# A change to a kernel

A Trainium2 kernel in raw Bass. Each change is traced through the code before it is run; then its result is given, and at the end why.

## The inputs

The reference program's inputs, by name, type and shape:

~~~text
x: float32 [6250, 256]
src: int32 [200000]
dst: int32 [200000]
edge_type_8: int32 [200000]
edge_weight: float32 [200000]
L0_gnn_W6: float32 [256, 256]
L0_gnn_b6: float32 [256]
L0_gnn_W7: float32 [256, 256]
L0_gnn_b7: float32 [256]
L0_gnn_Wp: float32 [256, 256]
L0_gnn_bp: float32 [256]
L0_mix_Wq: float32 [256, 256]
L0_mix_Wkv: float32 [512, 256]
L0_mix_Wproj: float32 [256, 256]
L0_mix_bproj: float32 [256]
L0_ffn_W_fx: float32 [256, 512]
L0_ffn_b_fx: float32 [512]
L0_ffn_W_x: float32 [256, 512]
L0_ffn_b_x: float32 [512]
L0_ffn_W_slice: float32 [64, 64]
L0_ffn_b_slice: float32 [64]
L0_ffn_W_q: float32 [64, 64]
L0_ffn_W_k: float32 [64, 64]
L0_ffn_W_v: float32 [64, 64]
L0_ffn_W_out: float32 [512, 256]
L0_ffn_b_out: float32 [256]
L0_ffn_temperature: float32 [1, 8, 1, 1]
L1_gnn_weight: float32 [8, 256, 256]
L1_gnn_bias: float32 [256]
L1_mix_t: float32 [4]
L1_mix_w_qkv: float32 [256, 384]
L1_mix_mem_kv: float32 [2, 4, 32, 4]
L1_mix_w_out: float32 [128, 256]
L1_mix_b_out: float32 [256]
L1_mix_g_out: float32 [256]
L1_mix_g_pre: float32 [256]
L1_ffn_Wr: float32 [256, 8]
L1_ffn_br: float32 [8]
L1_ffn_W1: float32 [8, 256, 512]
L1_ffn_b1: float32 [8, 512]
L1_ffn_W2: float32 [8, 512, 256]
L1_ffn_b2: float32 [8, 256]
L1_ffn_gamma: float32 [256]
L1_ffn_beta: float32 [256]
~~~

## The kernel

This version passes the check below. Parts that the changes do not touch are left out, as marked.

~~~python
import math
from contextlib import ExitStack
import concourse.bass as bass
from concourse import mybir
F32 = mybir.dt.float32
I32 = mybir.dt.int32
ALU = mybir.AluOpType
ACT = mybir.ActivationFunctionType
AX = mybir.AxisListType.X
P = 128
ds = bass.ds
LN_EPS = 1e-05
# ... lines 13 to 19 stand in the diff
    def link(self, ins):
        self.n += 1
        ins.then_inc(self.sem, 1)
        self.eng.wait_ge(self.sem, self.base + self.n)
def gps_layers(nc, a, dram, out):
    N, D = a["x"].shape
    E = a["src"].shape[0]
    H = D // P
    NT = -(-N // P)
    NPAD = NT * P
    TAIL = N - (NT - 1) * P
# ... lines 31 to 38 stand in the diff
    INNER = a["L0_ffn_W_fx"].shape[1]
    G = a["L0_ffn_W_slice"].shape[1]
    FH = INNER // G
    HID = a["L1_mix_w_out"].shape[0]
# ... lines 43 to 49 left out
    assert D == 256 and G == 64 and HID == P and 0 < JTAIL <= J
    ctx = ExitStack()
    with ctx:
        def sb(name, shape, dt=F32):
            return ctx.enter_context(nc.sbuf_tensor(name, shape, dt))
        def dma_sem(name):
            return ctx.enter_context(nc.semaphore(name))
        in_use = []
        def sem(name):
            held = nc.semaphore(name)
            in_use.append((held, held.__enter__()))
            return in_use[-1][1]
# ... lines 62 to 70 left out
        ACC = sb("ACC", [P, NB * D])
        BIG = sb("BIG", [P, max(4 * J, NB * P, 6144)])
        pair_idx = sb("pair_idx", [P, QB * P], I32)
        pair_lo = sb("pair_lo", [P, QB * P])
        norm = sb("norm", [P, QB * P])
        AR = sb("AR", [P, 6144 + 8 * 512])
# ... lines 77 to 85 stand in the diff
        brow = sb("brow", [1, 2048])
        pair_off = brow[:, 0:QB * P].bitcast(I32)
        iota = sb("iota", [P, P])
        ident = sb("ident", [P, P])
# ... lines 90 to 92 left out
        bcol = sb("bcol", [P, NB])
        qcol = sb("qcol", [P, QB])
        eps_ln = sb("eps_ln", [P, 1])
        eps_norm = sb("eps_norm", [P, 1])
# ... lines 97 to 102 left out
        bank = [ctx.enter_context(nc.psum_tensor(f"bank{k}", [P, 512], F32)) for k in range(8)]
        vec = nc.vector
        pe = nc.tensor
        act = nc.scalar
        def tile_of(X, t):
            return X[:, ds(t * D, D)]
        x_in, tail_clear, made = dma_sem("x_in"), sem("tail_clear"), sem("constants_made")
        with nc.Block() as block:
# ... lines 111 to 118 left out
            def _(dve):
# ... lines 120 to 123 left out
                vec.memset(eps_norm[:, :], NORM_EPS)
                vec.memset(ACC[:, :], 0.0)
            @block.gpsimd
            def _(pool):
                pool.iota(iota[:, :], pattern=[[1, P]], base=0, channel_multiplier=0,
                          allow_small_or_imprecise_dtypes=True)
                pool.iota(bcol[:, :], pattern=[[1, NB]], base=0, channel_multiplier=0,
                          allow_small_or_imprecise_dtypes=True)
                pool.iota(qcol[:, :], pattern=[[P, QB]], base=0, channel_multiplier=1,
# ... lines 133 to 146 left out
        src_i = ACC[:, 0:J].bitcast(I32)
        dst_i = ACC[:, J:2 * J].bitcast(I32)
        typ_i = ACC[:, 2 * J:3 * J].bitcast(I32)
        hi_i = ACC[:, 3 * J:4 * J].bitcast(I32)
        w_f = ACC[:, 4 * J:5 * J]
        hi = [TT[:, 1024:1024 + J], ACC[:, 6 * J:7 * J]]
        rec = BIG[:, 0:4 * J].rearrange("p (j f) -> p j f", f=4)
        padded, edges_in, rec_src, fields, rec_out, edge_chain = (
            sem("pad_set"), dma_sem("edges_in"), sem("dst_field"), sem("fields"), dma_sem("rec_out"), sem("edge_chain"))
        with nc.Block() as block:
# ... lines 157 to 161 left out
            def _(sp):
                sp.wait_ge(padded, 4)
                for v, n in ((src_i, "src"), (dst_i, "dst"), (typ_i, "edge_type_8"), (w_f, "edge_weight")):
                    e = a[n]
                    for lo, hi_ in ((0, 112), (112, P - 1)):
                        sp.dma_start(v[lo:hi_, :], e[lo * J:hi_ * J].rearrange("(p j) -> p j", j=J)).then_inc(edges_in, 16)
                    sp.dma_start(v[P - 1:P, 0:JTAIL], e[(P - 1) * J:E].rearrange("(p j) -> p j", p=1)).then_inc(edges_in, 16)
                sp.wait_ge(fields, 2)
                sp.dma_start(dram["rec"].rearrange("(p j) f -> p (j f)", p=P), BIG[:, 0:4 * J]).then_inc(rec_out, 16)
                sp.wait_ge(rec_out, 16)
            @block.scalar
            def _(s):
                s.wait_ge(edges_in, 12 * 16)
                act.copy(rec[:, :, 2], w_f).then_inc(fields, 1)
            @block.vector
            def _(dve):
                c = Chain(dve, edge_chain)
# ... lines 179 to 185 left out
        cnt, tot, base = (small[:, k * 64:k * 64 + NB] for k in range(3))
        mask = ACC[:, 0:J].bitcast(I32)
# ... lines 188 to 191 left out
        start = [sb("start0", [P, NB]), sb("start1", [P, NB])]
        end = [sb("end0", [P, NB]), sb("end1", [P, NB])]
        class Rank:
# ... lines 195 to 197 left out
            def on_vector(self, dve):
                key, chain, sums, places = self.key, self.chain, self.sums, pos_f[self.key]
                vec.memset(scan1, 1.0)
                with dve.Fori(0, NB) as b:
                    vec.tensor_scalar(maskf, hi[key], bcol[:, ds(b, 1)], None, ALU.is_equal, ALU.add,
                                      accum_out=cnt[:, ds(b, 1)]).then_inc(chain, 1)
# ... lines 204 to 207 left out
                c.link(vec.tensor_copy(tot, sums[:, 64:64 + NB]))
                c.link(vec.tensor_tensor_scan(end[key][:, :], ones[:, 0:NB], tot, 0.0, ALU.mult, ALU.add))
                c.link(vec.tensor_tensor(start[key][:, :], end[key][:, :], tot, ALU.subtract))
                c.link(vec.tensor_tensor(base, start[key][:, :], sums[:, 0:NB], ALU.add))
                c.link(vec.tensor_scalar(base, base, -1.0, None, ALU.add))
                c.link(vec.memset(places, 0.0))
                c0 = NB + c.n
                with dve.Fori(0, NB) as b:
                    c = Chain(dve, chain, c0 + b * 3)
                    c.link(vec.tensor_scalar(mask, hi[key], bcol[:, ds(b, 1)], None, ALU.is_equal))
                    c.link(vec.tensor_tensor_scan(scan, scan1, mask, base[:, ds(b, 1)], ALU.mult, ALU.add))
                    dve.nop(nofuse=True)
                    c.link(vec.copy_predicated(places, mask, scan))
            def on_tensor(self, t):
                t.wait_ge(self.counted, 1)
                t.wait_ge(self.chain, NB)
                pe.matmul(self.sums[:, 0:NB], tri[:, :], cnt, start=True, stop=True)
                pe.matmul(self.sums[:, 64:64 + NB], ones[:, :], cnt, start=True, stop=True).then_inc(self.bases, 1)
        STAGES, STAGED = 3, 8
        TURN = STAGES * STAGED
        TURNS = J // TURN
        PLACED = 5
        placed_rec = ACC[:, 0:PLACED * J].rearrange("p (j f) -> p j f", f=PLACED)
        place_field = ACC[:, 0:PLACED * J].bitcast(I32).rearrange("p (j f) -> p j f", f=PLACED)[:, :, 4]
        stage_buf = sb("stage_buf", [P, TURN * PLACED])
        stage_int = stage_buf[:, :].bitcast(I32)
        stage_loaded, records_put = ([dma_sem(f"{n}{g}") for g in range(STAGES)] for n in ("stage_loaded", "records_put"))
        turns_put = [0]
        def put_records(pool, until):
            table = dram["placed_rec"]
            def load(g, T_, n=STAGED):
                pool.nop(nofuse=True)
                pool.dma_start(stage_buf[:, g * STAGED * PLACED:(g * STAGED + n) * PLACED],
                               table[:, ds((T_ * TURN + g * STAGED) * PLACED, n * PLACED)]).then_inc(stage_loaded[g], 16)
# ... lines 242 to 249 left out
            def turn_of(T_, more=True):
                for g in range(STAGES):
                    put_stage(g, T_)
                    if g == 0:
                        if not (isinstance(T_, int) and T_ == 0):
                            pool.wait_ge(records_put[2], T_ * STAGED * 16)
                            load(2, T_)
                    elif more:
                        pool.wait_ge(records_put[g - 1], (T_ + 1) * STAGED * 16)
                        load(g - 1, T_ + 1)
            T0 = turns_put[0]
            last = until > TURNS
            stop = min(until, TURNS - 1)
            turns_put[0] = max(stop, 1)
            if T0 == 0:
                for g in range(STAGES):
                    load(g, 0)
                turn_of(0, TURNS > 1)
                T0 = 1
            if stop > T0:
                with pool.Fori(0, stop - T0) as i:
                    turn_of(i + T0)
            if last:
                if TURNS > 1:
                    turn_of(TURNS - 1, False)
                left = J - TURNS * TURN
                for g in range(-(-left // STAGED)):
                    n = min(STAGED, left - g * STAGED)
                    pool.wait_ge(records_put[g], TURNS * STAGED * 16)
                    load(g, TURNS, n)
                    put_stage(g, TURNS, n)
                for g in range(STAGES):
                    n = TURNS * STAGED + max(0, min(STAGED, left - g * STAGED))
# ... lines 283 to 285 left out
        lo_c = [parts[:, k * CB * P:k * CB * P + CB * P] for k in (0, 1)]
        hi_c = [parts[:, k * CB * P:k * CB * P + CB * P] for k in (2, 3)]
        w_c = parts[:, 4 * CB * P:5 * CB * P]
        int_a = ACC[:, 5 * CB * P:6 * CB * P].bitcast(I32)
        int_b = ACC[:, 6 * CB * P:7 * CB * P].bitcast(I32)
        degs = [small[:, 192:192 + NB], sb("deg_in_cols", [P, NB])[:, :]]
# ... lines 292 to 298 left out
        SC = J // RING
        SREST = J - SC * RING
        DEEP = 4
        with nc.Block() as block:
            @block.vector
            def _(dve):
# ... lines 305 to 307 left out
                for k in range(CB):
                    n = min(P, J - k * P)
                    dve.wait_ge(cr_tr, k + 1)
                    c0 = slice(k * P, k * P + n)
                    vec.tensor_copy(lo_c[0][:, c0], bank[0][:, 0:n])
                    vec.tensor_copy(lo_c[1][:, c0], bank[0][:, P:P + n])
                    vec.tensor_copy(w_c[:, c0], bank[0][:, 2 * P:2 * P + n]).then_inc(cr_cp, 1)
                dve.wait_ge(cr_cp, CB)
                c = Chain(dve, dg_ch)
                for k in (0, 1):
                    c.link(vec.tensor_copy(int_a[:, 0:J], lo_c[k][:, 0:J]))
                    c.link(vec.tensor_scalar(int_b[:, 0:J], int_a[:, 0:J], 7, None, ALU.arith_shift_right))
                    c.link(vec.tensor_copy(hi_c[k][:, 0:J], int_b[:, 0:J]))
                    c.link(vec.tensor_scalar(int_b[:, 0:J], int_a[:, 0:J], 127, None, ALU.bitwise_and))
                    c.link(vec.tensor_copy(lo_c[k][:, 0:J], int_b[:, 0:J]))
                dve.sem_inc(counted2, 2 * DEEP)
                def onehots(c, d):
# ... lines 325 to 332 stand in the diff
                        onehots(i * DEEP + d, d)
                for c in range(J - J % DEEP, J):
                    onehots(c, c % DEEP)
                dve.wait_ge(counted2, 2 * J + 2 + 2 * DEEP)
                vec.tensor_copy(degs[0], bank[1][:, 0:NB])
                vec.tensor_copy(degs[1], bank[2][:, 0:NB]).then_inc(degs_ready, 1)
# ... lines 339 to 342 left out
            def _(t):
# ... lines 344 to 353 left out
                for k in (0, 1):
                    pe.matmul(bank[1 + k][:, 0:NB], zeros[:, 0:P], zeros[:, 0:NB], start=True, stop=False, skip_group_check=True)
                def add(c, d):
# ... lines 357 to 363 stand in the diff
                        add(i * DEEP + d, d)
                for c in range(J - J % DEEP, J):
                    add(c, c % DEEP)
                for k in (0, 1):
                    pe.matmul(bank[1 + k][:, 0:NB], zeros[:, 0:P], zeros[:, 0:NB], start=False, stop=True,
# ... lines 369 to 371 left out
            def _(s):
                s.wait_ge(placed, 1)
                def stage(first, half, n):
                    cols = slice(half * HALF, half * HALF + n)
                    act.copy(idx_st[:, cols], pos[:, ds(first, n)])
                    act.copy(rec_st[:, half * HALF * 4:(half * HALF + n) * 4],
                             BIG[:, ds(first * 4, n * 4)]).then_inc(staged, 1)
                with s.Fori(0, SC) as i:
                    for half in range(2):
                        s.wait_ge(slotless, 2 * i + half + 1)
                        stage(i * RING + half * HALF, half, HALF)
                for half in range(2):
                    n = min(HALF, SREST - half * HALF)
                    if n > 0:
                        s.wait_ge(slotless, 2 * SC + half + 1)
                        stage(SC * RING + half * HALF, half, n)
            @block.gpsimd
            def _(pool):
                pool.sem_inc(slotless, 2)
                def scatter(half, n):
                    for k in range(half * HALF, half * HALF + n):
# ... lines 393 to 395 left out
                with pool.Fori(0, SC) as i:
                    for half in range(2):
                        pool.wait_ge(staged, 2 * i + half + 1)
                        pool.nop(nofuse=True)
                        scatter(half, HALF)
                    for half in range(2):
                        pool.wait_ge(sent[half], (i + 1) * HALF * 16)
                        pool.nop(nofuse=True)
                        pool.sem_inc(slotless, 1)
                for half in range(2):
                    n = min(HALF, SREST - half * HALF)
# ... lines 407 to 410 left out
                pool.wait_ge(sent[0], (SC * HALF + min(HALF, SREST)) * 16)
                pool.nop(nofuse=True)
                pool.wait_ge(sent[1], (SC * HALF + max(0, SREST - HALF)) * 16)
# ... lines 414 to 431 left out
        def ints(k):
            return small[:, k * 64:k * 64 + NB].bitcast(I32)
        first_c, last_c, npair, poi, f, qbucket, qchunk, junk = (
            sb(n, [P, max(QB, NB)]) for n in ("first_c", "last_c", "npair", "pairs_before", "fdiff", "qbucket", "qchunk", "junk"))
        qi = sb("qi", [P, QB], I32)
        off_i = sb("off_i", [P, QB], I32)
        def make_pairs(key):
            ch, made_q, got, tr, cp, offs = (sem(f"pair_chain{key}"), sem(f"pair_chunk{key}"), dma_sem(f"pair_rows{key}"),
                                             sem(f"pair_turned{key}"), sem(f"pair_copied{key}"), dma_sem(f"pair_off{key}"))
# ... lines 441 to 444 left out
            b_only = slice(0, NT)
            with nc.Block() as block:
                @block.vector
                def _(dve):
                    c = Chain(dve, ch)
# ... lines 450 to 466 left out
                    for k in range(QB):
                        c.link(vec.scalar_tensor_tensor(junk[:, b_only], poi[:, b_only], qcol[:, k:k + 1], ones[:, b_only],
                                                        ALU.is_le, ALU.mult, accum_out=qbucket[:, k:k + 1]))
                        c.link(vec.scalar_tensor_tensor(junk[:, 0:NT - 1], poi[:, 0:NT - 1], qcol[:, k:k + 1],
                                                        last_c[:, 0:NT - 1], ALU.is_le, ALU.mult,
                                                        accum_out=qchunk[:, k:k + 1]))
                    c.link(vec.tensor_tensor(qchunk[:, 0:QB], qchunk[:, 0:QB], qcol[:, :], ALU.add))
                    c.link(vec.tensor_scalar(qchunk[:, 0:QB], qchunk[:, 0:QB], f[:, 0:1], float(J - 1), ALU.add, ALU.min))
                    vec.tensor_copy(qi[:, :], qchunk[:, 0:QB])
                    c.link(vec.tensor_scalar(off_i[:, :], qbucket[:, 0:QB], float(P), None, ALU.mult))
                    c.link(vec.tensor_scalar(qbucket[:, 0:QB], qbucket[:, 0:QB], float(P), None, ALU.mult))
                    dve.nop().then_inc(made_q, 1)
                    key_f = 0 if key == 0 else 1
                    for k in range(QB):
# ... lines 481 to 487 left out
                        if key == 0:
                            vec.tensor_copy(pair_idx[:, cols], bank[0][:, P:2 * P]).then_inc(cp, 1)
# ... lines 490 to 513 left out
                def _(sp):
                    if key == 1:
                        sp.dma_start(BIG[:, 0:NB * P], dram["deg_in"].rearrange("(a n) -> a n", a=1)
                                     .broadcast_to([P, NB * P])).then_inc(offs, 16)
                    sp.wait_ge(made_q, 1)
                    with nc.allow_non_contiguous_dma(reason="one offset of a pair each"):
                        sp.dma_start(dram[f"off{key}"].rearrange("(k q) -> q k", q=P), off_i[:, :]).then_inc(offs, 16)
                    sp.wait_ge(offs, 32 if key == 1 else 16)
# ... lines 522 to 525 left out
        def layer_norm_stats(name, rows_of=None):
            st, ag, rt = sem(f"{name}_stats"), sem(f"{name}_aggregate"), sem(f"{name}_root")
            six = TT[:, 0:6 * NT].rearrange("p (t c) -> p t c", c=6)
            with nc.Block() as block:
                @block.vector
                def _(dve):
                    with dve.Fori(0, NT) as t:
                        vec.bn_stats(TT[:, ds(6 * t, 6)], tile_of(X if rows_of is None else rows_of, t)).then_inc(st, 1)
                    dve.wait_ge(st, NT)
                    c = Chain(dve, ag)
# ... lines 536 to 545 left out
                def _(s):
                    s.wait_ge(ag, 5)
                    act.activation(rstd[:, :], var, ACT.Sqrt, bias=eps_ln[:, 0:1]).then_inc(rt, 1)
        def normalize(out_ap, t):
            return vec.tensor_scalar(out_ap, tile_of(X, t), mean_var[:, ds(t, 1)], rstd[:, ds(t, 1)],
# ... lines 551 to 555 left out
        def product(out_ap, lhs, rhs, cols=None, last=True):
            n = rhs.shape[1] // H
            c0, c1 = cols or (0, n)
            for h in range(H):
                ins = pe.matmul(out_ap, lhs[:, h * P:(h + 1) * P], rhs[:, h * n + c0:h * n + c1],
                                start=h == 0, stop=last and h == H - 1)
            return ins
        def add_row(out_ap, row, last=True):
# ... lines 564 to 567 left out
        def bias_row(sp, at, name, done):
            n = a[name].shape[0]
            sp.dma_start(brow[0:1, at:at + n], a[name].rearrange("(a n) -> a n", a=1)).then_inc(done, 16)
            return brow[0:1, at:at + n]
        def tiles(eng, stages):
# ... lines 573 to 584 left out
            with eng.Fori(0, turns) as n:
# ... lines 586 to 626 left out
            sem(f"m0_{n}") for n in ("normalized", "turned", "turned_sb", "kv", "low", "exp", "k", "v", "done"))
        def vx(b):
            return T[4 + b][:, 0:H * 132]
# ... lines 630 to 636 stand in the diff
                    dve.wait_ge(done, t + 1)
                    dve.nop(nofuse=True)
                    if not first_use(u):
# ... lines 640 to 649 left out
            def _(sp):
                def store(t, b, rows_, u):
                    sp.wait_ge(nrm, t + 1)
                    sp.dma_start(dram["tab0"][ds(t * P, P), 0:D], T[0][:, b * D:(b + 1) * D]).then_inc(stored[b], 16)
# ... lines 654 to 657 left out
            def _(t_):
                t_.sem_inc(done, 2)
# ... lines 660 to 678 left out
            def _(s):
                for b in (0, 1):
                    for h in range(H):
                        act.copy(vx(b)[:, h * 132 + P:h * 132 + P + 1], ones[:, 0:1])
                def copy(t, b, rows_, u):
                    s.wait_ge(turned, t + 1)
                    act.copy(T[1][:, b * D:(b + 1) * D], bank[b][:, 0:D]).then_inc(turned_sb, 1)
                def values(t, b, rows_, u):
                    s.wait_ge(kv, t + 1)
                    act.copy(vx(b).rearrange("p (h c) -> p h c", c=132)[:, :, 0:P],
# ... lines 689 to 691 left out
                tiles(s, [(0, copy), (1, values)])
# ... lines 693 to 706 left out
                                     "denominator", "scaled", "turned2", "turned2_sb", "projected", "done"))
        def part(k, b):
            return T[k][:, b * D:(b + 1) * D]
# ... lines 710 to 716 stand in the diff
            @block.vector
            def _(dve):
                dve.sem_inc(done, 2)
# ... lines 720 to 722 left out
                def scale(t, b, rows_, u):
                    dve.wait_ge(att, t + 1)
                    c = Chain(dve, den, 2 * t)
# ... lines 726 to 738 left out
                def add(t, b, rows_, u):
                    dve.wait_ge(proj, t + 1)
                    vec.tensor_tensor(tile_of(X, t), tile_of(X, t), bank[6 + b][:, D:2 * D], ALU.add).then_inc(done, 1)
                tiles(dve, [(0, normal), (1, scale), (0, elu), (1, add)])
            @block.scalar
            def _(s):
                def copy(t, b, rows_, u):
                    s.wait_ge(turned, t + 1)
                    act.copy(part(1, b), bank[b][:, 0:D]).then_inc(turned_sb, 1)
                def copy2(t, b, rows_, u):
                    s.wait_ge(turned2, t + 1)
                    act.copy(part(5, b), bank[6 + b][:, 0:D]).then_inc(turned2_sb, 1)
# ... lines 751 to 753 left out
                tiles(s, [(0, copy), (1, copy2), (0, exp)])
            @block.tensor
            def _(t_):
# ... lines 757 to 775 left out
                    last.then_inc(qs, 1)
                def project(t, b, rows_, u):
                    t_.wait_ge(turned2_sb, t + 1)
# ... lines 779 to 904 stand in the diff
            staged, turned, turned_sb, prod, act_out, turned2, turned2_sb, proj, done = (
                sem(f"{name}_{n}") for n in ("staged", "turned", "turned_sb", "product", "relu", "turned2", "turned2_sb",
                                             "projected", "done"))
            stored = [dma_sem(f"{name}_stored{b}") for b in (0, 1)]
            def part(k, b):
                return T[k][:, b * D:(b + 1) * D]
# ... lines 911 to 917 stand in the diff
                    for k, n in enumerate(names):
                        load_halves(sp, w_g[k], a[f"L0_gnn_{n}"], w_in)
                        bias_row(sp, k * D, f"L0_gnn_b{n[1:]}", w_in)
                    if not last_layer:
                        def store(t, b, rows_, u):
                            sp.wait_ge(act_out, t + 1)
                            sp.dma_start(dram["tab1"][ds(t * P, P), :], part(2, b)).then_inc(stored[b], 16)
# ... lines 925 to 928 left out
                def _(dve):
                    def load(t, b, rows_, u):
                        dve.wait_ge(done, t + 1)
                        vec.tensor_copy(part(0, b), tile_of(ACC, t)).then_inc(staged, 1)
                    if not last_layer:
                        tiles(dve, [(0, load)])
                    else:
                        dve.sem_inc(done, 2)
                        def add(t, b, rows_, u):
                            dve.wait_ge(proj, t + 1)
                            vec.tensor_tensor(tile_of(X, t), tile_of(X, t), bank[6 + b][:, 0:D], ALU.add).then_inc(done, 1)
                        tiles(dve, [(0, load), (1, add)])
                @block.scalar
                def _(s):
                    def copy(t, b, rows_, u):
                        s.wait_ge(turned, t + 1)
                        act.copy(part(1, b), bank[b][:, 0:D]).then_inc(turned_sb, 1)
                    def relu(t, b, rows_, u):
                        s.wait_ge(prod, t + 1)
                        if not last_layer and not first_use(u):
                            s.wait_ge(stored[b], 16 * u)
                        act.activation(part(2, b), bank[2 + b][:, 0:D], ACT.Relu).then_inc(act_out, 1)
                        if not last_layer:
                            s.wait_ge(act_out, t + 1)
                            s.sem_inc(done, 1)
                    def copy2(t, b, rows_, u):
                        s.wait_ge(turned2, t + 1)
                        act.copy(part(3, b), bank[4 + b][:, 0:D]).then_inc(turned2_sb, 1)
                    if not last_layer:
                        s.sem_inc(done, 2)
                        tiles(s, [(0, copy), (1, relu)])
                    else:
                        tiles(s, [(0, copy), (1, copy2), (0, relu)])
                @block.tensor
                def _(t_):
                    t_.wait_ge(w_in, 64 if last_layer else 32)
# ... lines 965 to 978 left out
                    if last_layer:
# ... lines 980 to 993 left out
        w_slice, w_qk, w_kk, w_vk = (BIG[0:G, 5120 + k * G:5120 + (k + 1) * G] for k in range(4))
        b_xt = BIG[0:G, 5376:5376 + FH]
        temp = BIG[:, 5392:5392 + FH]
        b_fx = BIG[:, 5408:5408 + NPR * G]
        tok_n = BIG[:, 5664:5664 + 2 * NPR]
# ... lines 999 to 1003 left out
        with nc.Block() as block:
            @block.sync
            def _(sp):
# ... lines 1007 to 1011 left out
                with nc.allow_non_contiguous_dma(reason="a bias as columns"):
# ... lines 1013 to 1019 left out
            def _(dve):
                dve.wait_ge(w_in, 16 * 11)
                c = Chain(dve, w_ch)
# ... lines 1023 to 1039 left out
            def _(t):
                t.wait_ge(w_in, 16 * 11)
                for h in range(FH):
                    for c in range(H):
                        at = h * D + c * P
                        last = pe.transpose(bank[at // 512][0:G, at % 512:at % 512 + P],
# ... lines 1046 to 1066 left out
        def heads(v):
            return v.rearrange("p (h g) -> p h g", g=G)
        def spread(v, n, g):
            return v.rearrange("p (h a) -> p h a", a=1).broadcast_to([n, v.shape[1], g])
# ... lines 1071 to 1077 stand in the diff
                    sp.wait_ge(slw, t + 1)
                    sp.dma_start(dram["sw"][ds(t * P, P), :], swb[b]).then_inc(stored[b], 16)
                tiles(sp, [(0, store)])
                for b in (0, 1):
                    sp.wait_ge(stored[b], 16 * ((NT + 1 - b) // 2))
            @block.vector
            def _(dve):
# ... lines 1085 to 1087 left out
                def top(t, b, rows_, u):
                    dve.wait_ge(lg, t + 1)
                    c = Chain(dve, mx_ch, 4 * t)
# ... lines 1091 to 1093 left out
                def share(t, b, rows_, u):
# ... lines 1095 to 1097 left out
                    c = Chain(dve, mx_ch, 4 * t + 2)
# ... lines 1099 to 1104 left out
            def _(s):
                for b in (0, 1):
                    for k in range(NPR):
                        act.copy(fxb[b][:, k * 132 + P:k * 132 + P + 1], ones[:, 0:1])
                def copy(t, b, rows_, u):
                    s.wait_ge(turned, t + 1)
                    act.copy(T[1][:, b * D:(b + 1) * D], bank[b][:, 0:D]).then_inc(turned_sb, 1)
# ... lines 1112 to 1114 left out
                def features(t, b, rows_, u):
                    s.wait_ge(fx, t + 1)
                    act.copy(fxb[b].rearrange("p (k c) -> p k c", c=132)[:, :, 0:P],
                             bank[4 + b][:, :].rearrange("p (k c) -> p k c", c=P)).then_inc(fx_sb, 1)
                tiles(s, [(0, copy), (0, exp), (0, features)])
            @block.tensor
            def _(t_):
                t_.sem_inc(done, 2)
# ... lines 1123 to 1142 left out
        tok = BIG[:, 0:NPR * G]
        tok_t, q_t, k_t, v_t, prob = (BIG[0:G, 512 * (k + 1):512 * (k + 2)] for k in range(5))
        prob_t = BIG[0:G, 512 * 6:512 * 7]
# ... lines 1146 to 1153 left out
        red = BIG[0:G, 5700:5700 + FH]
        with nc.Block() as block:
# ... lines 1156 to 1165 left out
            def _(dve):
                c = Chain(dve, a_ch)
# ... lines 1168 to 1173 left out
                for k in range(NPR):
                    c.link(vec.tensor_scalar(b_fx[:, k * G:(k + 1) * G], b_fx[:, k * G:(k + 1) * G], wsum[:, k:k + 1], None, ALU.mult))
                    for par in range(2):
                        r = slice(par * G, (par + 1) * G)
# ... lines 1178 to 1180 left out
                assert c.n == TOK_STEPS
# ... lines 1182 to 1239 left out
        with nc.Block() as block:
# ... lines 1241 to 1244 left out
            def _(sp):
                def load(t, b, rows_, u):
                    sp.wait_ge(done, t + 1)
                    sp.dma_start(T[b], dram["sw"][ds(t * P, P), :]).then_inc(loaded[b], 16)
                tiles(sp, [(0, load)])
            @block.scalar
            def _(s):
                def copy(t, b, rows_, u):
                    s.wait_ge(turned, t + 1)
                    act.copy(T[2 + b], bank[b][:, :]).then_inc(turned_sb, 1)
                tiles(s, [(0, copy)])
            @block.vector
            def _(dve):
                dve.sem_inc(done, 2)
                def add(t, b, rows_, u):
                    dve.wait_ge(prod, t + 1)
                    vec.tensor_tensor(tile_of(X, t), tile_of(X, t), bank[2 + b][:, 0:D], ALU.add).then_inc(done, 1)
# ... lines 1262 to 1291 left out
        with nc.Block() as block:
            @block.sync
            def _(sp):
# ... lines 1295 to 1300 left out
                def store(t, b, rows_, u):
                    sp.wait_ge(mov_a, t + 1)
                    sp.wait_ge(mov_v, t + 1)
                    sp.dma_start(tab2_rows[ds(t * P, P), :, :], xt_sb[b].rearrange("p (r d) -> p r d", r=R)).then_inc(stored[b], 16)
                    sp.dma_start(dram["qkv"][ds(t * P, P), :], qkv_sb[b]).then_inc(stored[b], 16)
# ... lines 1306 to 1309 left out
            def _(dve):
# ... lines 1311 to 1314 left out
                dve.sem_inc(done, 2)
# ... lines 1316 to 1318 left out
                def move(t, b, rows_, u):
                    if not first_use(u):
                        dve.wait_ge(stored[b], 32 * u)
                    for k in (1, 3):
                        dve.wait_ge(prods, 4 * t + k + 1)
                        ins = vec.tensor_copy(xt_sb[b][:, k * 512:(k + 1) * 512], bank[2 + k][:, :])
                    ins.then_inc(mov_v, 1)
# ... lines 1326 to 1328 left out
                    dve.sem_inc(done, 1)
                tiles(dve, [(0, normal), (1, move)])
            @block.scalar
            def _(s):
                def copy(t, b, rows_, u):
                    s.wait_ge(turned, t + 1)
                    act.copy(T[1][:, b * D:(b + 1) * D], bank[b][:, 0:D]).then_inc(turned_sb, 1)
                    s.wait_ge(nrm, t + 1)
                    if not first_use(t):
                        s.wait_ge(squares, t)
                    s.nop(nofuse=True)
                    act.activation(T[4][:, 0:D], T[0][:, b * D:(b + 1) * D], ACT.Square,
                                   accum_out=sumsq[:, ds(t, 1)]).then_inc(squares, 1)
                def move(t, b, rows_, u):
# ... lines 1343 to 1348 left out
                    act.copy(qkv_sb[b], bank[6 + b][:, 0:3 * HID]).then_inc(mov_a, 1)
# ... lines 1350 to 1380 left out
        with nc.Block() as block:
            @block.sync
            def _(sp):
# ... lines 1384 to 1390 left out
                def load(t, b, rows_, u):
                    if not first_use(u):
                        sp.wait_ge(km_ch, t - 1)
                    sp.dma_start(T[b][:, 0:HID], dram["qkv"][ds(t * P, P), HID:2 * HID]).then_inc(loaded[b], 16)
                tiles(sp, [(0, load)])
            @block.scalar
            def _(s):
                act.activation(inv_n, sumsq[:, :], ACT.Sqrt).then_inc(m_rt, 1)
# ... lines 1399 to 1429 left out
        with nc.Block() as block:
            @block.sync
            def _(sp):
                def load(t, b, rows_, u):
                    sp.wait_ge(done, t + 1)
                    sp.dma_start(T[b][:, 0:2 * HID], dram["qkv"][ds(t * P, P), HID:3 * HID]).then_inc(loaded[b], 16)
                tiles(sp, [(0, load)])
            @block.vector
            def _(dve):
                vec.memset(mem_v[:, P:P + 1], 1.0)
                vec.tensor_tensor(mem_k, mem_k, krow[0:MEM, :], ALU.subtract).then_inc(mm_ch, 1)
                def lower(t, b, rows_, u):
# ... lines 1442 to 1444 left out
                    vec.tensor_scalar(vb[b][:, 0:HID], T[b][:, HID:2 * HID], inv_n[:, ds(t, 1)], None, ALU.mult).then_inc(vs_, 1)
# ... lines 1446 to 1457 left out
            def _(t_):
                t_.sem_inc(done, 2)
# ... lines 1460 to 1497 left out
        with nc.Block() as block:
            @block.sync
            def _(sp):
                def load(t, b, rows_, u):
                    sp.wait_ge(done, t + 1)
                    sp.dma_start(T[b][:, 0:HID], dram["qkv"][ds(t * P, P), 0:HID]).then_inc(loaded[b], 16)
# ... lines 1504 to 1522 left out
            def _(s):
# ... lines 1524 to 1526 left out
                def copy(t, b, rows_, u):
                    s.wait_ge(qt, t + 1)
                    act.copy(T[4 + b][:, 0:HID], bank[b][:, 0:HID]).then_inc(qts, 1)
                def keep(t, b, rows_, u):
                    s.wait_ge(outp, t + 1)
                    act.copy(tile_of(ACC, t), bank[2 + b][:, 0:D]).then_inc(ysb, 1)
                    s.wait_ge(ysb, t + 1)
                    s.nop(nofuse=True)
                    act.activation(T[6][:, b * D:(b + 1) * D], tile_of(ACC, t), ACT.Square, accum_out=sumsq[:, ds(t, 1)]).then_inc(done, 1)
                    s.wait_ge(done, t + 3)
                s.sem_inc(done, 2)
# ... lines 1538 to 1550 left out
        with nc.Block() as block:
            @block.scalar
            def _(s):
                act.activation(inv_n, sumsq[:, :], ACT.Sqrt).then_inc(r_rt, 1)
# ... lines 1555 to 1719 left out
        with nc.Block() as block:
            @block.vector
            def _(dve):
                dve.sem_inc(done, 2)
# ... lines 1724 to 1726 left out
                def add(t, b, rows_, u):
                    dve.wait_ge(prod, t + 1)
                    vec.tensor_tensor(tile_of(ACC, t), T[0][:, b * D:(b + 1) * D], bank[6 + b][:, 0:D], ALU.add).then_inc(done, 1)
                tiles(dve, [(0, normal), (1, add)])
            @block.scalar
            def _(s):
                def copy(t, b, rows_, u):
                    s.wait_ge(turned, t + 1)
                    act.copy(T[1][:, b * D:(b + 1) * D], bank[b][:, 0:D]).then_inc(turned_sb, 1)
                def gelu(t, b, rows_, u):
                    for e in (0, 1):
                        s.wait_ge(hid, 2 * t + e + 1)
                        for k in range(FC):
                            ins = act.activation(hsb[e][b][:, k * P:(k + 1) * P], bank[2 + 2 * e + b][:, k * P:(k + 1) * P],
                                                 ACT.Gelu, bias=b1_col[:, e * FC + k:e * FC + k + 1])
                        ins.then_inc(act_out, 1)
                tiles(s, [(0, copy), (0, gelu)])
# ... lines 1744 to 1767 left out
        with nc.Block() as block:
# ... lines 1769 to 1773 left out
            def _(dve):
                c = Chain(dve, z_ch)
# ... lines 1776 to 1791 left out
def kernel(**inputs):
# ... lines 1793 to 1799 left out
        arrays[f"in_{name}"] = v
        a[name] = nc.dram_tensor(f"in_{name}", v.shape, mybir.dt.from_np(v.dtype), kind="ExternalInput").ap()
    N, D = inputs["x"].shape
    E = inputs["src"].shape[0]
# ... lines 1804 to 1810 stand in the diff
        "rec": ([P * J, 4], F32), "rec_by_src": ([P * J, 4], F32), "rec_by_dst": ([P * J, 4], F32),
        "placed_rec": ([P, 5 * J], F32),
        "off0": ([QB * P], I32), "off1": ([QB * P], I32), "deg_in": ([(NT + 1) * P], F32),
# ... lines 1814 to 1821 left out
~~~

## The check

Each version is built for the chip and then run in the instruction-level simulator with its race detector on. The run must end, and the outputs must be finite and agree with the reference within bounds. A version can fail by a data race, a semaphore race, a deadlock, NaN or inf, wrong values, a read of memory that it has not written, or a refusal by the build. The simulator fills memory that was never written with NaN and refuses most reads of bytes that still belong to an earlier tile. The race detector takes semaphore waits and drains, with what follows from them, as order. Queue order serves between TensorE's matmuls and transposes, except in the row-tile case below; on another engine it does not order a compute instruction's write after an earlier compute instruction's read, whatever the distance. It also counts as data races, when nothing orders them, two engines on one PSUM bank and 32-partition quadrant, reads included; two matmuls from different row tiles of one tiling mode into one bank and quadrant; and two Pool instructions in which different Q7 cores both read or both write the same 16 partitions, the cores being counted from each operand's start partition. A wait on an engine's compute instruction covers its earlier compute instructions. Most reads of SBUF or PSUM bytes last written under another tensor's name are refused, padding included.

## Change 1, to the kernel above

~~~diff
--- before.py
+++ after.py
@@ -13,7 +13,9 @@
 NORM_EPS = 1e-12
 RING = 16
 HALF = RING // 2
-BANKS = 4
+GROUP = 8
+GROUPS = 3
+SLOTS = GROUP * GROUPS
 class Chain:
     def __init__(self, eng, sem, base=0):
         self.eng, self.sem, self.base, self.n = eng, sem, base, 0
@@ -31,8 +33,8 @@
     J = -(-E // P)
     JTAIL = E - (P - 1) * J
     CB = -(-J // P)
-    QB = -(-(J + NT - 1) // P)
-    QR = -(-(J + NT - 1) // RING)
+    QR = -(-(J + NT - 1) // SLOTS)
+    QB = -(-QR * SLOTS // P)
     NB = NT + 1
     TW = D + 4
     R = a["L1_gnn_weight"].shape[0]
@@ -77,9 +79,11 @@
         W = AR[:, 0:6144]
         TT = AR[:, 6144:6144 + 8 * 512]
         T = [TT[:, k * 512:(k + 1) * 512] for k in range(8)]
-        ring = AR[:, 0:RING * TW].rearrange("p (k c) -> p k c", k=RING)
-        rows = [AR[:, k * TW:(k + 1) * TW] for k in range(RING)]
-        sel = [AR[:, RING * TW + k * P:RING * TW + (k + 1) * P] for k in range(RING)]
+        ring = AR[:, 0:SLOTS * TW].rearrange("p (k c) -> p k c", k=SLOTS)
+        rows = [AR[:, k * TW:(k + 1) * TW] for k in range(SLOTS)]
+        sel = [AR[:, SLOTS * TW + k * P:SLOTS * TW + (k + 1) * P] for k in range(SLOTS)]
+        AFTER = SLOTS * (TW + P)
+        onehot_at = [AR[:, RING * TW + k * P:RING * TW + (k + 1) * P] for k in range(16)]
         pos = AR[:, 0:J].bitcast(I32)
         idx_st = AR[:, J:J + RING].bitcast(I32)
         rec_st = AR[:, J + RING:J + 5 * RING]
@@ -325,8 +329,8 @@
                     for k in (0, 1):
                         s = 4 * d + 2 * k
                         dve.wait_ge(counted2, 2 * c + k + 1)
-                        vec.tensor_scalar(sel[s], iota[:, :], lo_c[k][:, ds(c, 1)], None, ALU.is_equal)
-                        vec.tensor_scalar(sel[s + 1][:, 0:NB], bcol[:, :], hi_c[k][:, ds(c, 1)], w_c[:, ds(c, 1)],
+                        vec.tensor_scalar(onehot_at[s], iota[:, :], lo_c[k][:, ds(c, 1)], None, ALU.is_equal)
+                        vec.tensor_scalar(onehot_at[s + 1][:, 0:NB], bcol[:, :], hi_c[k][:, ds(c, 1)], w_c[:, ds(c, 1)],
                                           ALU.is_equal, ALU.mult).then_inc(onehot, 1)
                 with dve.Fori(0, J // DEEP) as i:
                     for d in range(DEEP):
@@ -357,7 +361,7 @@
                     for k in (0, 1):
                         s = 4 * d + 2 * k
                         t.wait_ge(onehot, 2 * c + k + 1)
-                        pe.matmul(bank[1 + k][:, 0:NB], sel[s], sel[s + 1][:, 0:NB],
+                        pe.matmul(bank[1 + k][:, 0:NB], onehot_at[s], onehot_at[s + 1][:, 0:NB],
                                   start=False, stop=False, skip_group_check=True).then_inc(counted2, 1)
                 with t.Fori(0, J // DEEP) as i:
                     for d in range(DEEP):
@@ -630,7 +634,7 @@
         with nc.Block() as block:
             @block.gpsimd
             def _(pool):
-                put_records(pool, TURNS * 14 // 64)
+                put_records(pool, TURNS * 7 // 65)
             @block.vector
             def _(dve):
                 def normal(t, b, rows_, u):
@@ -710,7 +714,7 @@
         with nc.Block() as block:
             @block.gpsimd
             def _(pool):
-                put_records(pool, TURNS * 30 // 64)
+                put_records(pool, TURNS * 16 // 65)
             @block.sync
             def _(sp):
                 bias_row(sp, 0, "L0_mix_bproj", bias_in)
@@ -779,126 +783,125 @@
                     product(bank[6 + b][:, D:2 * D], part(5, b), wproj_t, last=False)
                     add_row(bank[6 + b][:, D:2 * D], brow[0:1, 0:D]).then_inc(proj, 1)
                 tiles(t_, [(1, attend), (0, turn1), (1, turn2), (0, query), (1, project)])
-        NPAIR = QR * RING
-        assert NPAIR + HALF <= QB * P
-        landed_sems = [dma_sem(f"landed{k}") for k in range(RING)]
+        NPAIR = QR * SLOTS
+        landed = [dma_sem(f"landed{k}") for k in range(SLOTS)]
         turn_no = [0]
         def aggregate(name, table, width, off, weighted, norms):
-            off_in, cleared, idx_ready, landed, chosen, summed, added, di_ch, rooted = (
-                dma_sem(f"{name}_off_in"), sem(f"{name}_cleared"), sem(f"{name}_idx_ready"), landed_sems, sem(f"{name}_chosen"), sem(f"{name}_summed"),
-                sem(f"{name}_added"), sem(f"{name}_norm_chain"), sem(f"{name}_rooted"))
+            off_in, cleared, idx_ready, chosen, summed, added, di_ch, rooted = (
+                dma_sem(f"{name}_off_in"), sem(f"{name}_cleared"), sem(f"{name}_idx_ready"), sem(f"{name}_chosen"),
+                sem(f"{name}_summed"), sem(f"{name}_added"), sem(f"{name}_norm_chain"), sem(f"{name}_rooted"))
             before = turn_no[0] * QR
             turn_no[0] += 1
-            idx_at = AR[:, 6400:6400 + RING].bitcast(I32)
-            junk = AR[:, 6528:6528 + P]
-            n_in = AR[:, 6784:6784 + HALF]
-            d_root = AR[:, 6800:6800 + HALF]
+            idx_at = AR[:, AFTER:AFTER + SLOTS].bitcast(I32)
+            n_in = AR[:, AFTER + 192:AFTER + 192 + GROUP]
+            d_root = AR[:, AFTER + 208:AFTER + 208 + GROUP]
+            STEPS = GROUP + 3
             with nc.Block() as block:
                 @block.sync
                 def _(sp):
                     sp.dma_start(pair_off, off.rearrange("(a n) -> a n", a=1)).then_inc(off_in, 16)
                 @block.scalar
                 def _(s):
-                    def stage(m, half):
-                        s.wait_ge(summed, HALF * (m + 1))
-                        act.copy(idx_at[:, half * HALF:(half + 1) * HALF],
-                                 pair_idx[:, ds(m * HALF, HALF)]).then_inc(idx_ready, 1)
+                    def stage(m, g):
+                        s.wait_ge(summed, GROUP * (m + 1))
+                        act.copy(idx_at[:, g * GROUP:(g + 1) * GROUP],
+                                 pair_idx[:, ds(m * GROUP, GROUP)]).then_inc(idx_ready, 1)
+                    def turn_of_ring(i, last=False):
+                        for g in range(GROUPS):
+                            m = GROUPS * i + g
+                            if norms:
+                                s.wait_ge(di_ch, m * STEPS + GROUP + 1)
+                                act.activation(d_root, n_in, ACT.Sqrt, bias=eps_norm[:, 0:1]).then_inc(rooted, 1)
+                            if not (last and g):
+                                stage(m + 2, (g + 2) % GROUPS)
                     stage(0, 0)
-                    with s.Fori(0, QR) as i:
-                        for half in range(2):
-                            m = 2 * i + half
-                            if half == 0:
-                                stage(m + 1, 1)
-                            else:
-                                s.wait_ge(summed, HALF * (m + 2))
-                                act.copy(idx_at[:, 0:HALF], pair_idx[:, ds((m + 1) * HALF, HALF)]).then_inc(idx_ready, 1)
-                            if norms:
-                                s.wait_ge(di_ch, m * (HALF + 3) + HALF + 1)
-                                act.activation(d_root, n_in, ACT.Sqrt, bias=eps_norm[:, 0:1]).then_inc(rooted, 1)
+                    stage(1, 1)
+                    with s.Fori(0, QR - 1) as i:
+                        turn_of_ring(i)
+                    turn_of_ring(QR - 1, True)
                 @block.gpsimd
                 def _(pool):
                     with pool.Fori(0, QR) as i:
-                        for half in range(2):
-                            pool.wait_ge(idx_ready, 2 * i + half + 1)
+                        for g in range(GROUPS):
+                            pool.wait_ge(idx_ready, GROUPS * i + g + 1)
                             pool.nop(nofuse=True)
-                            for k in range(half * HALF, (half + 1) * HALF):
+                            for k in range(g * GROUP, (g + 1) * GROUP):
                                 pool.indirect_dma_start(rows[k][:, 0:width], None, table,
                                                         bass.IndirectOffsetOnAxis(ap=idx_at[:, k:k + 1], axis=0)
                                                         ).then_inc(landed[k], 16)
                 @block.tensor
                 def _(t):
-                    t.sem_inc(summed, RING)
+                    t.sem_inc(summed, SLOTS)
                     with t.Fori(0, QR) as i:
-                        for half in range(2):
-                            t.wait_ge(chosen, 2 * i + half + 1)
-                            for k in range(half * HALF, (half + 1) * HALF):
+                        for g in range(GROUPS):
+                            t.wait_ge(chosen, GROUPS * i + g + 1)
+                            for j in range(GROUP):
+                                k = g * GROUP + j
                                 t.wait_ge(landed[k], 16 * (i + 1 + before))
-                                t.wait_ge(added, i * RING + k + 1)
-                                pe.matmul(bank[k % BANKS][:, 0:D], sel[k], rows[k][:, 0:D], start=True, stop=True).then_inc(summed, 1)
+                                t.wait_ge(added, i * SLOTS + k + 1)
+                                pe.matmul(bank[j][:, 0:D], sel[k], rows[k][:, 0:D], start=True, stop=True).then_inc(summed, 1)
                 @block.vector
                 def _(dve):
                     dve.wait_ge(off_in, 16)
                     vec.memset(ACC[:, :], 0.0).then_inc(cleared, 1)
                     dve.wait_ge(cleared, 1)
-                    dve.sem_inc(added, BANKS)
+                    dve.sem_inc(added, GROUP)
                     regs = [dve.alloc_register(f"{name}_r{k}") for k in range(4)]
                     def offsets(m, quarter):
                         dve.nop(nofuse=True)
-                        dve.load(regs, pair_off[0:1, ds(m * HALF + 4 * quarter, 4)])
+                        dve.load(regs, pair_off[0:1, ds(m * GROUP + 4 * quarter, 4)])
                         return [dve.snap(r, min_val=0, max_val=NT * P) for r in regs]
-                    def pick_degrees(m):
+                    def pick_degrees(m, g):
                         for q in range(2):
                             offs = offsets(m, q)
                             for j in range(4):
                                 k = q * 4 + j
                                 vec.scalar_tensor_tensor(
-                                    junk, iota[:, :], pair_lo[:, ds(m * HALF + k, 1)], BIG[:, ds(offs[j], P)],
+                                    sel[g * GROUP + k], iota[:, :], pair_lo[:, ds(m * GROUP + k, 1)], BIG[:, ds(offs[j], P)],
                                     ALU.is_equal, ALU.mult, accum_out=n_in[:, k:k + 1]).then_inc(di_ch, 1)
-                                dve.wait_ge(di_ch, m * (HALF + 3) + k + 1)
-                    def choose(i, m, half):
+                    def choose(i, m, g):
+                        at = slice(g * GROUP, (g + 1) * GROUP)
                         if norms:
-                            for k in range(HALF):
-                                dve.wait_ge(landed[half * HALF + k], 16 * (i + 1 + before))
-                            c = Chain(dve, di_ch, m * (HALF + 3) + HALF)
-                            c.link(vec.tensor_tensor(n_in, n_in, ring[:, half * HALF:(half + 1) * HALF, D], ALU.mult))
+                            dve.wait_ge(di_ch, m * STEPS + GROUP)
+                            for k in range(GROUP):
+                                dve.wait_ge(landed[g * GROUP + k], 16 * (i + 1 + before))
+                            c = Chain(dve, di_ch, m * STEPS + GROUP)
+                            c.link(vec.tensor_tensor(n_in, n_in, ring[:, at, D], ALU.mult))
                             dve.wait_ge(rooted, m + 1)
                             c.link(vec.reciprocal(d_root, d_root))
-                            c.link(vec.tensor_tensor(norm[:, ds(m * HALF, HALF)], norm[:, ds(m * HALF, HALF)], d_root, ALU.mult))
-                        for k in range(HALF):
-                            lo = pair_lo[:, ds(m * HALF + k, 1)]
+                            c.link(vec.tensor_tensor(norm[:, ds(m * GROUP, GROUP)], norm[:, ds(m * GROUP, GROUP)], d_root, ALU.mult))
+                        for k in range(GROUP):
+                            lo = pair_lo[:, ds(m * GROUP + k, 1)]
                             if weighted:
-                                ins = vec.tensor_scalar(sel[half * HALF + k], iota[:, :], lo,
-                                                        norm[:, ds(m * HALF + k, 1)], ALU.is_equal, ALU.mult)
+                                ins = vec.tensor_scalar(sel[g * GROUP + k], iota[:, :], lo,
+                                                        norm[:, ds(m * GROUP + k, 1)], ALU.is_equal, ALU.mult)
                             else:
-                                ins = vec.tensor_scalar(sel[half * HALF + k], iota[:, :], lo, None, ALU.is_equal)
+                                ins = vec.tensor_scalar(sel[g * GROUP + k], iota[:, :], lo, None, ALU.is_equal)
                         ins.then_inc(chosen, 1)
-                    def add(i, m, half):
+                    def add(i, m, g):
                         for q in range(2):
                             offs = offsets(m, q)
                             for j in range(4):
-                                k = half * HALF + q * 4 + j
-                                n = i * RING + k
-                                dve.wait_ge(summed, RING + n + 1)
-                                dve.wait_ge(added, BANKS + n)
+                                n = i * SLOTS + g * GROUP + q * 4 + j
+                                dve.wait_ge(summed, SLOTS + n + 1)
+                                dve.wait_ge(added, GROUP + n)
                                 at = ACC[:, ds(offs[j] * H, D)]
-                                vec.tensor_tensor(at, at, bank[k % BANKS][:, 0:D], ALU.add).then_inc(added, 1)
+                                vec.tensor_tensor(at, at, bank[q * 4 + j][:, 0:D], ALU.add).then_inc(added, 1)
                     def turn_of_ring(i, last=False):
-                        for half in range(2):
-                            m = 2 * i + half
-                            ahead = not (last and half)
-                            nxt = (i + 1, m + 1, 0) if half else (i, m + 1, 1)
-                            if ahead:
-                                pick_degrees(m + 1) if norms else choose(*nxt)
-                            add(i, m, half)
-                            if ahead and norms:
-                                choose(*nxt)
+                        for g in range(GROUPS):
+                            m = GROUPS * i + g
+                            if not (last and g == GROUPS - 1):
+                                if norms:
+                                    pick_degrees(m + 1, (g + 1) % GROUPS)
+                                choose(i + (g + 1) // GROUPS, m + 1, (g + 1) % GROUPS)
+                            add(i, m, g)
                     if norms:
-                        pick_degrees(0)
+                        pick_degrees(0, 0)
                     choose(0, 0, 0)
                     with dve.Fori(0, QR - 1) as i:
                         turn_of_ring(i)
                     turn_of_ring(QR - 1, True)
-                    dve.wait_ge(added, BANKS + NPAIR)
+                    dve.wait_ge(added, GROUP + NPAIR)
         w_g = [W[:, k * H * D:(k + 1) * H * D] for k in range(3)]
         def graph_dense(name, last_layer):
             w_in = dma_sem(f"{name}_weights_in")
@@ -911,7 +914,7 @@
             with nc.Block() as block:
                 @block.gpsimd
                 def _(pool):
-                    put_records(pool, TURNS * (48 if last_layer else 38) // 64)
+                    put_records(pool, TURNS * (34 if last_layer else 22) // 65)
                 @block.sync
                 def _(sp):
                     names = ("W7", "Wp") if last_layer else ("W6",)
@@ -1071,7 +1074,7 @@
         with nc.Block() as block:
             @block.gpsimd
             def _(pool):
-                put_records(pool, TURNS * 58 // 64)
+                put_records(pool, TURNS * 50 // 65)
             @block.sync
             def _(sp):
                 def store(t, b, rows_, u):
@@ -1804,7 +1807,7 @@
     R = inputs["L1_gnn_weight"].shape[0]
     NT = -(-N // P)
     J = -(-E // P)
-    QB = -(-(J + NT - 1) // P)
+    QB = -(-(-(-(J + NT - 1) // SLOTS)) * SLOTS // P)
     NPAD = NT * P
     INNER = inputs["L0_ffn_W_fx"].shape[1]
     scratch = {
~~~

### Trace

1. Hunks in order.
- Constants: `BANKS` goes; `GROUP = 8`, `GROUPS = 3`, `SLOTS = 24` arrive.
- Sizes: `QR` counts rings of 24, and `QB` covers `QR * SLOTS`.
- AR views: `ring`, `rows`, `sel` get 24 slots; `AFTER` and `onehot_at` are new.
- Degree counting, vector and tensor sides: `sel` becomes `onehot_at`.
- `put_records` shares for the mixing and attention blocks.
- `aggregate`: three groups of 8 slots, 8 PSUM banks, 24 `landed` semaphores, `STEPS = 11`, degree scratch moved into `sel`, and `choose` ahead of `add`.
- `put_records` shares for the graph and slice blocks.
- `QB` in `kernel`.

2. Sizes. In `kernel`, `-(-(J + NT - 1) // SLOTS)` is QR; the outer part negates it, multiplies by 24, floors by P and negates again, giving ceil(24·QR/128). The kernel body's `-(-QR * SLOTS // P)` gives the same. Therefore `off0`, `off1`, `pair_idx` and `pair_off` agree. The removed assert protected a staging read past NPAIR, so step 6 must show that no such read remains. Padding is now at most 23 pairs rather than 15. The printed pair code sends a padding bucket to at most NT·P, which addresses tile NT of ACC; ACC has NB = NT+1 tiles, so that fits. The margin of `QB * P` within the 2048 words of `brow` is not formed here.

3. AR layout. TW = 260. Rows occupy 0..6240 and `sel` 6240..9312, so `AFTER` = 24·388 = 9312. `idx_at` is 9312..9336, `n_in` 9504..9512 and `d_root` 9520..9528. AR has 6144+4096 = 10240 words, so everything fits without overlap. All of it carries the name AR. The printed users of TT and T are in other Blocks, and `put_records` uses the separate `stage_buf`.

4. One-hot slots. `onehot_at` begins at 16·260 = 4160, where the old `sel` began. The largest s+1 is 4·3+2+1 = 15, and 16 views exist. Writer, reader and the `counted2` waits are the same, so only the name changed.

5. Does `put_records` skip or repeat turns? The shares 7, 16, 22, 34, 50 over 65 rise in the same program order as 14, 30, 38, 48, 58 over 64. A share that gives 0 still takes the `T0 == 0` branch, runs turn 0 and sets `turns_put` to 1. A share that gives `stop <= T0` skips the loop. The final call is in left-out lines; by the code shown, `last` finishes all remaining turns from `turns_put[0]`. Prefetched stages remain in `stage_buf` between calls. No turn is lost.

6. Index staging. ACT issues groups 0 and 1, then m+2 at each m. The last turn keeps g=0 only: m = 3(QR-1), so group 3QR-1. The total is 2+3(QR-1)+1 = 3QR stages, matching the pool's waits 1..3QR, and the largest index read ends at NPAIR. The assert is not needed.
Can staging overwrite indices that a gather still reads? Stage m waits `summed >= 8(m+1)`. With the initial 24, group 3 needs 32, meaning all 8 matmuls of group 0 are done; each waited on its `landed[k]`, so its gather had fully completed. The same chain protects the gathered rows. The norm column `ring[:, at, D]` is read by DVE before `chosen`, which those matmuls also waited for.

7. Gather counts. Each slot receives 16 once per ring turn. At i=0 of the first call the wait is 16; at QR-1 it is 16·QR. The second call begins with `before = QR`, and the semaphores persist. Each slot has a semaphore of its own, which matches the Trainium skill's rule on DMA completion: one semaphore per in-flight slot, waiting for the full count.

8. PSUM. Slot j of every group uses bank j. The matmul for pair n waits `added >= n+1`; with the initial 8, pair 8 needs 9, meaning the add of pair 0 is complete. The add of n waits `summed >= 24+n+1` and `added >= 8+n`, so it follows its matmul and the previous add. PE may write bank j+1 while DVE reads bank j, but these are different banks, which the PSUM page states do not collide. ACC's read-modify-writes are serialized even if two pairs share a bucket.

9. Degree chain. `pick_degrees` dropped its per-instruction wait. Does that leave a write race? The shared `junk` is gone: k writes `sel[g * GROUP + k]` and `n_in[:, k:k+1]`, both disjoint across k. Then `choose` waits `m*11+8`. Numerically: pick 0 reaches 8, the three links reach 9, 10, 11, pick 1 reaches 19, and `choose` waits 11+8 = 19. That wait also orders the second write of `sel` after the first, and all `n_in` writes before the multiply.
Is `n_in` still being read by ACT when pick m+1 writes it? `choose(m)` waited `rooted >= m+1` before its reciprocal, so the Sqrt of m has finished. Is `d_root` overwritten early? ACT for m+1 waits (m+1)·11+9, beyond the final norm multiply of m at m·11+11. Closed both ways.

10. Reuse of `sel`. Pick m+1 writes group (m+1)%3, last read by the matmuls of m-2. DVE has already executed `add(m-2)`, whose waits cover all eight of those matmuls. For m=2, group 3 overwrites group 0 after `add(0)`. The unnormalized path has the same order. The write in `choose(m-2)` is earlier through `chosen` and then `summed`.

11. Registers. Removing the waits puts a reload of `regs` close behind four dynamic instructions. The values go through `snap`, `offsets` keeps its `nop(nofuse=True)`, and `add` also reloads while its last consumer may be in flight. The number of snaps in the loop body rises from 32 to 48 with norms; the Trainium skill does not say how many registers can be held, so this stays a small build risk.

12. Deadlock, since `choose(m+1)` now precedes `add(m)` with norms. It needs landed m+1, so stage m+1 needs matmuls m-2, already consumed by `add(m-2)`. It needs root m+1, which ACT reaches after stage m+2; that stage needs matmuls m-1, consumed by `add(m-1)`. Both predate this point on DVE. Then `add(m)` needs matmuls m, which need `chosen` m and adds of m-1, both present. Start: `summed` = 24 allows stages 0, 1 and 2; root 0 needs `di_ch` 9, produced by the first link after landed 0. At the end DVE waits `added` = 8+NPAIR, exactly the total.

13. Operands. Pick writes fp32 [P,128] `sel`, with both SBUF inputs starting at partition 0. Matmul outputs are 256 fp32 in one bank. Eight more persistent DMA semaphores are used; the total in use is left out.

14. Weighing. The riskiest new access is degree scratch written into `sel` without intervening waits; `dve.wait_ge(di_ch, m * STEPS + GROUP)` and the earlier `add` close it. No printed line shows a race, hang or overrun. The remaining doubt is build resources and hidden users of the renamed views. The forecast is a pass.

Verdict before the run: it passes the check (chance of passing: 83 in 100).

### Result

The version passed the check.

## Why change 1 passed

A near version failed with a data race:

~~~text
RaceCondition: Single-core race (core 0)
WRITE(AR) without proper synchronization with prior op WRITE(AR) which is DVE instruction #7398, but this WRITE is only synchronized with DVE instructions through #7397.
[cut]
~~~

From that version to this one:

~~~diff
--- before.py
+++ after.py
@@ -794,5 +794,4 @@
             turn_no[0] += 1
             idx_at = AR[:, AFTER:AFTER + SLOTS].bitcast(I32)
-            junk = AR[:, AFTER + 32:AFTER + 32 + P]
             n_in = AR[:, AFTER + 192:AFTER + 192 + GROUP]
             d_root = AR[:, AFTER + 208:AFTER + 208 + GROUP]
@@ -853,5 +852,5 @@
                         dve.load(regs, pair_off[0:1, ds(m * GROUP + 4 * quarter, 4)])
                         return [dve.snap(r, min_val=0, max_val=NT * P) for r in regs]
-                    def pick_degrees(m):
+                    def pick_degrees(m, g):
                         for q in range(2):
                             offs = offsets(m, q)
@@ -859,5 +858,5 @@
                                 k = q * 4 + j
                                 vec.scalar_tensor_tensor(
-                                    junk, iota[:, :], pair_lo[:, ds(m * GROUP + k, 1)], BIG[:, ds(offs[j], P)],
+                                    sel[g * GROUP + k], iota[:, :], pair_lo[:, ds(m * GROUP + k, 1)], BIG[:, ds(offs[j], P)],
                                     ALU.is_equal, ALU.mult, accum_out=n_in[:, k:k + 1]).then_inc(di_ch, 1)
                     def choose(i, m, g):
@@ -894,9 +893,9 @@
                             if not (last and g == GROUPS - 1):
                                 if norms:
-                                    pick_degrees(m + 1)
+                                    pick_degrees(m + 1, (g + 1) % GROUPS)
                                 choose(i + (g + 1) // GROUPS, m + 1, (g + 1) % GROUPS)
                             add(i, m, g)
                     if norms:
-                        pick_degrees(0)
+                        pick_degrees(0, 0)
                     choose(0, 0, 0)
                     with dve.Fori(0, QR - 1) as i:
~~~

The likeliest break is the degree pass. The old `dve.wait_ge(di_ch, m * (HALF + 3) + k + 1)` after each `scalar_tensor_tensor` is gone, so eight such instructions run with no wait between them.

They stay safe because each writes its own `sel[g * GROUP + k]` and its own `n_in[:, k:k + 1]`. `dve.wait_ge(di_ch, m * STEPS + GROUP)` then covers all eight before `n_in` is multiplied or `sel` rewritten: 8 for m=0, 19 for m=1. The slots that the pick of m+1 writes are free because `add(m-2)`, already run on DVE, waited on all eight matmuls that last read that group.

The near version wrote every element product into one `junk`, a view of AR. The message reports a WRITE(AR) not synchronized with DVE #7398, only through #7397. The message names neither instruction's kind, but the lines that differ only move this output, so these are two `scalar_tensor_tensor` writes of `junk`. Moving the output to separate slots removes the overlap, and passing `g` picks the group. The kernel before the change also shared `junk`, protected by the removed per-instruction wait.

The deciding rule comes from the check's text, which takes semaphore waits and drains as order, and from the message: queue order on DVE did not order these two writes to the same bytes. The Vector page likewise warns that same-engine order does not make a read-after-write safe.

On a chip. No chip run of this version is shown, and a pass in the simulator leaves that open.

The trace in hindsight. Step 9 decided it: it asked whether the dropped wait left a write race and closed it with disjoint `sel` and `n_in` outputs and the wait for 8 and then 19. Step 10 closed the slot reuse through `add(m-2)`.



Step 11 left the number of registers open, and step 13 the total of semaphores; the pass settles that the build accepts both. Step 2 left the room in `brow` open, and the pass settles that for the tested shapes. Step 5's final `put_records` call rested on left-out lines.

To carry over. When a wait between instructions of one engine is removed, check every output, the unwanted element output beside `accum_out` included, for bytes shared by two instructions, and find the wait that orders the next write or read of each.
